# A change to a kernel

A Trainium2 kernel in raw Bass. Each change is traced through the code before it is run; then its result is given, and at the end why.

## The inputs

From the reference program:

~~~python
kernel_name = 'mk_prb_d1_jaxref_r8_1aa76d'
_drawn_inputs = setup_inputs
def setup_inputs(seed: int=0):
    np.random.seed(seed)
    _w = jnp.asarray
    def _L0_attn_setup():
        import jax, jax.numpy as jnp
        import numpy as np
        NUM_HEADS = 32
        NUM_KV_HEADS = 8
        HEAD_DIM = 128
        key = jax.random.key(seed)
        ks = jax.random.split(key, 5)
        B, S, H = (2, 256, 512)
        Dq = NUM_HEADS * HEAD_DIM
        Dkv = NUM_KV_HEADS * HEAD_DIM
        return {'hidden_states': jax.random.normal(ks[0], (B, S, H), jnp.float32), 'w_q': jax.random.normal(ks[1], (H, Dq), jnp.float32) * 0.02, 'w_k': jax.random.normal(ks[2], (H, Dkv), jnp.float32) * 0.02, 'w_v': jax.random.normal(ks[3], (H, Dkv), jnp.float32) * 0.02, 'w_o': jax.random.normal(ks[4], (Dq, H), jnp.float32) * 0.02}
    _L0_attn_in = _L0_attn_setup()
    def _L0_ffn_setup():
        import jax, jax.numpy as jnp
        import numpy as np
        TOP_K = 2
        key = jax.random.key(seed)
        k0, k1, k2 = jax.random.split(key, 3)
        B, S, D, H, E = (4, 256, 512, 512, 8)
        sc = 1.0 / np.sqrt(D).astype(np.float32)
        x = jax.random.normal(k0, (B, S, D), dtype=jnp.float32)
        W_gate = jax.random.normal(k1, (D, E), dtype=jnp.float32) * sc
        b_gate = jnp.zeros((E,), dtype=jnp.float32)
        W_e = jax.random.normal(k2, (E, D, H), dtype=jnp.float32) * sc
        b_e = jnp.zeros((E, H), dtype=jnp.float32)
        return {'x': x, 'W_gate': W_gate, 'b_gate': b_gate, 'W_e': W_e, 'b_e': b_e}
    _L0_ffn_in = _L0_ffn_setup()
    _d = {'L0_attn_hidden_states': _L0_attn_in['hidden_states'], 'L0_attn_w_q': _L0_attn_in['w_q'], 'L0_attn_w_k': _L0_attn_in['w_k'], 'L0_attn_w_v': _L0_attn_in['w_v'], 'L0_attn_w_o': _L0_attn_in['w_o'], 'L0_ffn_W_gate': _L0_ffn_in['W_gate'], 'L0_ffn_b_gate': _L0_ffn_in['b_gate'], 'L0_ffn_W_e': _L0_ffn_in['W_e'], 'L0_ffn_b_e': _L0_ffn_in['b_e']}
    _x0 = _d['L0_attn_hidden_states']
    _d['L0_attn_hidden_states'] = jax.random.normal(jax.random.fold_in(jax.random.key(seed), 1), (4, 512, 512), dtype=_x0.dtype)
    del _x0
    return _d
def setup_inputs(seed=0):
    import zlib
    import numpy as np
    out = dict(_drawn_inputs(seed))
    spreads = {'L0_ffn_b_gate': (0.0, 0.1), 'L0_ffn_b_e': (0.0, 0.1)}
    factors = {'L0_attn_w_q': 4.961, 'L0_attn_w_k': 4.986}
    for name, (base, spread) in spreads.items():
        noise = np.random.default_rng([zlib.crc32(name.encode()), seed]).standard_normal(out[name].shape)
        drawn = base * np.exp(spread * noise) if base else spread * noise
        out[name] = jnp.asarray(drawn.astype(out[name].dtype))
    for name, factor in factors.items():
        out[name] = (out[name] * factor).astype(out[name].dtype)
    return out
~~~

## The kernel

This version passes the check below. Parts that the changes do not touch are left out, as marked.

~~~python
from contextlib import ExitStack
import concourse.bass as bass
from concourse import mybir
ALU = mybir.AluOpType
ACT = mybir.ActivationFunctionType
AX_X = mybir.AxisListType.X
F32 = mybir.dt.float32
F16 = mybir.dt.float16
I32 = mybir.dt.int32
U32 = mybir.dt.uint32
ABSMAX = bass.bass_isa.ReduceOp.absmax
P = 128
HEAD = 128
# ... lines 14 to 17 left out
HI, LO = 0, 1
PARTS = ((HI, HI), (HI, LO), (LO, HI))
def attention_moe(nc, x, w_q, w_k, w_v, w_o, w_gate, b_gate, w_e, b_e, out):
    B, S, D = x.shape
    T = B * S
    NT = T // P
    KT = D // P
    NKV = w_k.shape[1] // HEAD
    NQ = w_q.shape[1] // HEAD
    R = NQ // NKV
    NE = w_gate.shape[1]
    QT = S // P
    NIT = NKV * B
    NH = NIT * R
    NS = (TOP * T + NE * (P - 1)) // P
    RING = 3
# ... lines 34 to 44 stand in the diff
            return where.enter_context(nc.sbuf_tensor(name, shape, dt))
        def pb(name, shape, dt):
            return ctx.enter_context(nc.psum_tensor(name, shape, dt))
        def sem(name):
            return ctx.enter_context(nc.semaphore(name))
        acc = sb("acc", [P, NT, D], F32)
        xt = sb("xt", [P, 2, KT, T], F16)
        wst = sb("wst", [P, 1280], F32)
        wst_q = wst[:, 0:512].rearrange("p (k c) -> p k c", k=KT)
# ... lines 54 to 56 left out
        wring = sb("wring", [P, 12288], F16)
        wq = wring[:, 0:8192].rearrange("p (h s k c) -> p h s k c", h=2 * R, s=2, k=KT)
        wk = wring[:, 8192:10240].rearrange("p (h k s c) -> p h k s c", h=2, k=KT, s=2)
        wv = wring[:, 10240:12288].rearrange("p (h k s c) -> p h k s c", h=2, k=KT, s=2)
        ident = sb("ident", [P, P], F16)
# ... lines 62 to 77 left out
        be = sb("be", [P, NE, D], F32, early)
# ... lines 79 to 109 left out
        before = sb("before", [P, P], F16, early)
# ... lines 111 to 125 left out
        hot_tile = sb("hot_tile", [P, 4, NS], F16, early)
# ... lines 127 to 131 left out
        epow = sb("epow", [P, NE + 1], F32, early)
        einv = sb("einv", [P, NE + 1], F32, early)
        escale = sb("escale", [P, NE + 1], F32, early)
        eundo = sb("eundo", [P, NE + 1], F32, early)
# ... lines 136 to 141 stand in the diff
        ps_split = sb("ps_split", [P, 2, 2, CAUSAL], F16)
        pT = sb("pT", [P, 2, 2, CAUSAL], F16)
        oT = sb("oT", [P, 2, R, 2, S], F16)
        rowmax = sb("rowmax", [P, 2, QT], F32)
# ... lines 146 to 157 stand in the diff
        be_loaded = sem("be_loaded")
        scan_loaded = sem("scan_loaded")
        first_loaded = sem("first_loaded")
        w_loaded = sem("w_loaded")
        stored = sem("stored")
        consts = sem("consts")
# ... lines 164 to 203 left out
        w_ready = sem("w_ready")
        q_filled, q_hi, q_ready = sem("q_filled"), sem("q_hi"), sem("q_ready")
        k_filled, k_hi, k_ready = sem("k_filled"), sem("k_hi"), sem("k_ready")
        v_filled, v_hi, v_ready = sem("v_filled"), sem("v_hi"), sem("v_ready")
        s_filled = sem("s_filled")
        s_masked = sem("s_masked")
        bias_ready = sem("bias_ready")
        exp_done = sem("exp_done")
# ... lines 212 to 218 stand in the diff
        out_v = out.rearrange("b (t p) d -> b p t d", p=P)
        wq_v = w_q.rearrange("(k p) c -> p k c", p=P)
        wk_v = w_k.rearrange("(k p) c -> p k c", p=P)
        wv_v = w_v.rearrange("(k p) c -> p k c", p=P)
        wo_v = w_o.rearrange("(h p) n -> p h n", p=P)
        xrows = nc.dram_tensor("xrows", [T, 2 * D], F16, kind="Internal").ap()
# ... lines 225 to 230 left out
        FIRST = [(scan[:, 512 * i:512 * (i + 1)].rearrange("p (k c) -> p k c", k=KT), view[:, :, h * HEAD:(h + 1) * HEAD],
                  dst, m)
# ... lines 233 to 237 left out
        PIECES = [(3, 0, 4, 1, 0), (4, None, None, None, 1), (None, None, None, None, 2)]
        NP = len(PIECES)
# ... lines 240 to 242 left out
        def _(sp):
            for b in range(B):
                sp.dma_start(acc[:, b * QT:(b + 1) * QT, :], x_v[b]).then_inc(x_loaded[b], 16)
            sp.dma_start(wg32[:, :, :], w_gate.rearrange("(k p) e -> p k e", p=P)).then_inc(gate_loaded, 16)
            sp.dma_start(bg[:, :], b_gate.partition_broadcast(P)).then_inc(gate_loaded, 16)
# ... lines 248 to 252 left out
            for t in range(NT):
                sp.wait_ge(xlo_done, t + 1)
                sp.dma_start(xrows[t * P:(t + 1) * P, :],
                             xs[:, t % 4].rearrange("p s d -> p (s d)")).then_inc(xrow_stored[t % 4], 16)
                if t in (10, 12):
                    e = 6 + (t - 10) // 2
                    sp.wait_ge(we_done, e - 5)
                    load_expert(e)
            sp.wait_ge(we_done, 6)
            sp.dma_start(be[:, :, :], b_e.partition_broadcast(P)).then_inc(be_loaded, 16)
            def load_scan(c):
                sp.wait_ge(scan_free, c + 1)
                for i, (view, n) in enumerate(scan_v):
                    sp.dma_start(scanned(i), view[:, bass.ds(c * n, n)]).then_inc(scan_loaded, 16)
            def store_y(u, k):
                sp.wait_ge(relu_done, RING * u + k + 1)
                sp.dma_start(yrows[bass.ds((RING * u + k) * P, P), :], y[:, k, :]).then_inc(y_free[k], 16)
# ... lines 270 to 275 left out
            sp.wait_ge(scan_free, SCANS + 1)
            for where, src, _, _ in FIRST:
                sp.dma_start(where, src).then_inc(first_loaded, 16)
            def load_piece(q, kv, o):
                if q is not None:
                    sp.dma_start(wst_q, wq_v[:, :, bass.ds(q * HEAD, HEAD)]).then_inc(w_loaded, 16)
                if kv is not None:
                    block, col = bass.ds(kv % KT, 1), bass.ds((kv // R) * HEAD, HEAD)
                    sp.dma_start(wst_k, wk_v[:, block, col]).then_inc(w_loaded, 16)
                    sp.dma_start(wst_v, wv_v[:, block, col]).then_inc(w_loaded, 16)
                sp.dma_start(wst_o, wo_v[:, bass.ds(o, 1), :]).then_inc(w_loaded, 16)
            load_piece(PIECES[0][0], PIECES[0][2], PIECES[0][4])
            for k in range(RING):
                store_y(NS // RING - 1, k)
# ... lines 290 to 300 stand in the diff
            for t in range(QT):
                sp.wait_ge(out_added, QT * (NIT - 1) + t + 1)
                sp.dma_start(out_v[B - 1][:, t, :], acc[:, (B - 1) * QT + t, :]).then_inc(stored, 16)
            sp.wait_ge(stored, 16 * (B - 1 + QT))
        @block.gpsimd
        def _(pool):
            pool.memset(ident[:, :], 0.0).then_inc(consts, 1)
            pool.memset(causal[:, :], 0.0).then_inc(consts, 1)
            pool.wait_ge(consts, 2)
            pool.affine_select(out=ident[:, :], in_=ident[:, :], compare_op=ALU.not_equal, fill=1.0, base=0,
                               pattern=[[-1, P]], channel_multiplier=1).then_inc(consts, 1)
            pool.affine_select(out=causal[:, S - P:S], in_=causal[:, S - P:S], compare_op=ALU.is_ge, fill=MASKED,
                               base=0, pattern=[[-1, P]], channel_multiplier=1).then_inc(consts, 1)
            pool.iota(iota8[:, :], pattern=[[1, NE]], base=0, channel_multiplier=0,
                      allow_small_or_imprecise_dtypes=True).then_inc(consts, 1)
            pool.iota(iotap[:, :], pattern=[[1, P]], base=0, channel_multiplier=0,
                      allow_small_or_imprecise_dtypes=True).then_inc(consts, 1)
            pool.iota(iotas[:, :], pattern=[[P, NS]], base=0, channel_multiplier=0,
                      allow_small_or_imprecise_dtypes=True).then_inc(consts, 1)
            pool.iota(iotan[:, :], pattern=[[1, NS]], base=0, channel_multiplier=0,
                      allow_small_or_imprecise_dtypes=True).then_inc(consts, 1)
            pool.iota(token[:, :], pattern=[[P, NT]], base=0, channel_multiplier=1,
                      allow_small_or_imprecise_dtypes=True).then_inc(consts, 1)
            pool.memset(ones[:, :], 1.0).then_inc(consts, 1)
            pool.memset(before[:, :], 0.0).then_inc(consts, 1)
            pool.wait_ge(consts, 11)
            pool.affine_select(out=before[:, :], in_=before[:, :], compare_op=ALU.is_ge, fill=1.0, base=0,
                               pattern=[[-1, P]], channel_multiplier=1).then_inc(consts, 1)
# ... lines 329 to 332 left out
            def expert_lo(e):
                pool.wait_ge(we_scaled, e + 1)
                pool.tensor_tensor(we[:, e, LO, :], stage[e], we[:, e, HI, :], ALU.subtract).then_inc(we_done, 1)
# ... lines 336 to 368 left out
        def _(act):
# ... lines 370 to 374 left out
            def normalise(t):
# ... lines 376 to 385 left out
                act.activation(xs[:, t % 4, HI, :], xn[:, t % 2, :], ACT.Copy).then_inc(xhi_done, 1)
            def copy_xt(t):
                act.wait_ge(xt_filled, t + 1)
                act.activation(xt[:, :, :, t * P:(t + 1) * P],
                               tra[t % 2][:, :].rearrange("p (s k c) -> p s k c", s=2, k=KT),
                               ACT.Copy).then_inc(xt_done, 1)
            def expert_hi(e):
                act.wait_ge(escale_done, e // 2 + 1)
                scale = escale[:, e + 1:e + 2]
                act.activation(we[:, e, HI, :], stage[e], ACT.Copy, scale=scale).then_inc(we_hi, 1)
                act.wait_ge(we_hi, e + 1)
                act.activation(stage[e], stage[e], ACT.Copy, scale=scale).then_inc(we_scaled, 1)
            deviations(0)
            for t in range(NT):
# ... lines 400 to 404 left out
                if t == 7:
                    act.wait_ge(escale_done, 1)
                    act.activation(wg[:, HI], wg32[:, :, :], ACT.Copy, scale=escale[:, 0:1]).then_inc(wghi_done, 1)
# ... lines 408 to 412 left out
            def copy_xg(u, k):
                i = RING * u + k
                act.wait_ge(xg_filled, i + 1)
                act.activation(xgT[:, k], xbank[k].rearrange("p (s k c) -> p s k c", s=2, k=KT),
                               ACT.Copy).then_inc(xgT_free, 1)
# ... lines 418 to 431 left out
            def first_high(i):
                where, _, dst, m = FIRST[i]
                act.activation(dst(HI), where, ACT.Copy, scale=wscale[:, m:m + 1]).then_inc(first_hi, 1)
            def weights_hi(piece, q, kv, o):
                if q is not None:
                    act.activation(wq[:, bass.ds(q % (2 * R), 1), HI], wst_q, ACT.Copy, scale=wscale[:, 0:1])
                if kv is not None:
                    group, block = bass.ds((kv // R) % 2, 1), bass.ds(kv % KT, 1)
                    act.activation(wk[:, group, block, HI], wst_k, ACT.Copy, scale=wscale[:, 1:2])
                    act.activation(wv[:, group, block, HI], wst_v, ACT.Copy, scale=wscale[:, 2:3])
                act.activation(wo[:, bass.ds(o % (2 * R), 1), HI], wst_o, ACT.Copy,
                               scale=wscale[:, 3:4]).then_inc(w_hi, 1)
            def q_high(bank, h, slot):
                act.wait_ge(q_filled, h + 1)
                act.activation(qT[:, slot, HI, :], gen[bank][:, :], ACT.Copy).then_inc(q_hi, 1)
            def k_high(bank, it):
# ... lines 448 to 456 stand in the diff
                    a = SCORE_AT[i]
                    row = pr[:, slot, a:a + P * (i + 1)]
                    last = act.activation(row, row, ACT.Exp, bias=negmax[:, slot, i:i + 1],
                                          scale=score_scale[:, 0:1], accum_out=rowsum[:, slot, i:i + 1])
                last.then_inc(exp_done, 1)
            def prologue_piece_hi(i):
                if i:
# ... lines 464 to 479 stand in the diff
            act.wait_ge(first_loaded, 16 * len(FIRST))
            for i in range(len(FIRST)):
                first_high(i)
            for k in range(RING):
# ... lines 484 to 490 stand in the diff
                prologue_piece_hi(i)
            def pair(it, first=False, last=False):
                for r in range(R):
# ... lines 494 to 511 stand in the diff
                        weights_hi(it + NP, it + 5, it + 5, it + 3)
            pair(0, first=True)
            with act.Fori(1, NIT - 1) as it:
                pair(it)
            pair(NIT - 1, last=True)
            o_high(NH - 1, NIT - 1, R - 1)
        @block.vector
        def _(dve):
            chain = [0]
            def link(ins):
                chain[0] += 1
                ins.then_inc(dve_chain, 1)
# ... lines 524 to 538 left out
            def stats(b):
                tiles = range(b * QT, (b + 1) * QT)
                dve.wait_ge(x_loaded[b], 16)
                for t in tiles:
                    ins = dve.bn_stats(bn[:, t % QT, :], acc[:, t, :])
                link(ins)
                for t in tiles:
                    ins = dve.bn_aggr(mv[:, t, :], bn[:, t % QT, :])
                ins.then_inc(stats_done, 1)
# ... lines 548 to 553 left out
            def low(t):
                dve.wait_ge(xhi_done, t + 1)
                dve.tensor_tensor(xs[:, t % 4, LO, :], xn[:, t % 2, :], xs[:, t % 4, HI, :],
                                  ALU.subtract).then_inc(xlo_done, 1)
            def expert_max(e):
                dve.wait_ge(we_loaded[e], 16)
                ins = dve.tensor_reduce(emax[:, e + 1:e + 2], stage[e], AX_X, ALU.max, apply_absolute_value=True)
                if e % 2:
                    ins.then_inc(emax_done, 1)
# ... lines 563 to 569 left out
            for t in range(NT):
# ... lines 571 to 583 left out
                if t == 7:
                    dve.wait_ge(wghi_done, 1)
                    dve.scalar_tensor_tensor(out=wg[:, LO], in0=wg32[:, :, :], scalar=escale[:, 0:1], in1=wg[:, HI],
                                             op0=ALU.mult, op1=ALU.subtract).then_inc(wg_done, 1)
# ... lines 588 to 592 left out
            for t in range(NT):
                ins = dve.max(top8[:, t, :], logits[:, t, :])
            link(ins)
            for t in range(NT):
                ins = dve.max_index(top8i[:, t, :], top8[:, t, :], logits[:, t, :])
            link(ins)
            link(dve.tensor_copy(top2[:, :, :], top8i[:, :, 0:TOP]))
            dve.wait_ge(consts, 12)
# ... lines 601 to 639 left out
            dve.tensor_copy(source[:, :], gen[0][:, 0:NS]).then_inc(routed, 1)
            dve.memset(carrier[:, 1, 1:2], 0.0).then_inc(ybank_free, RING)
            def scan_max(c):
                dve.wait_ge(scan_loaded, 64 * (c + 1))
                for i in range(4):
                    ins = dve.tensor_reduce(wmax[:, i, bass.ds(c, 1)], scanned(i), AX_X, ALU.max,
                                            apply_absolute_value=True)
                ins.then_inc(scan_free, 1)
# ... lines 648 to 679 left out
            def first_low(i):
                where, _, dst, m = FIRST[i]
                dve.wait_ge(first_hi, i + 1)
                lower(dst(LO), where, dst(HI), m).then_inc(first_ready, 1)
            def weights_lo(piece, q, kv, o):
# ... lines 685 to 695 left out
                lower(a[:, :, LO].rearrange("p e n -> p (e n)"), wst_o,
                      a[:, :, HI].rearrange("p e n -> p (e n)"), 3).then_inc(w_ready, 1)
            def add_ffn(it, first):
                if not first:
                    dve.wait_ge(out_added, QT * (it - 1) + 2)
# ... lines 701 to 703 left out
            def mask_rows(h, slot, fills=(0, 1, 2)):
                if not (isinstance(h, int) and h < 2) and 0 in fills:
                    dve.wait_ge(p_split, h - 1)
                for u in fills:
                    tiles = SCORE_FILLS[u]
                    dve.wait_ge(s_filled, 3 * h + u + 1)
                    dve.memset(carrier[:, slot, u:u + 1], 0.0)
                    at = 0
# ... lines 712 to 718 stand in the diff
                    ins.then_inc(s_masked, 1)
                if 2 not in fills:
                    return
                dve.wait_ge(s_masked, 3 * h + 3)
                dve.tensor_scalar(negmax[:, slot, :], rowmax[:, slot, :], neg_score_scale[:, 0:1], None,
                                  ALU.mult).then_inc(bias_ready, 1)
            def split_hi(h, slot):
# ... lines 726 to 732 stand in the diff
                    ins = dve.tensor_scalar(ps_split[:, slot, HI, a:a + w], pr[:, slot, a:a + w],
                                            rinv[:, slot, i:i + 1], None, ALU.mult)
                ins.then_inc(p_hi, 1)
            def split_lo(h, slot):
                dve.wait_ge(p_hi, h + 1)
                for i in range(QT):
                    a, w = SCORE_AT[i], P * (i + 1)
                    ins = dve.scalar_tensor_tensor(out=ps_split[:, slot, LO, a:a + w], in0=pr[:, slot, a:a + w],
                                                   scalar=rinv[:, slot, i:i + 1], in1=ps_split[:, slot, HI, a:a + w],
                                                   op0=ALU.mult, op1=ALU.subtract)
                ins.then_inc(p_split, 1)
            def q_low(bank, h, slot):
                dve.wait_ge(q_hi, h + 1)
                dve.tensor_tensor(qT[:, slot, LO, :], gen[bank][:, :], qT[:, slot, HI, :],
                                  ALU.subtract).then_inc(q_ready, 1)
            def k_low(bank, it):
                dve.wait_ge(k_hi, it + 1)
# ... lines 750 to 757 stand in the diff
                dve.tensor_tensor(o[:, :, LO], att[r % 2][:, :].unsqueeze(1), o[:, :, HI], ALU.subtract).then_inc(o_ready, 1)
            def add_out(bank, it, t):
                dve.wait_ge(out_filled, QT * it + t + 1)
                a = acc[:, bass.ds((it % B) * QT + t, 1), :].rearrange("p e n -> p (e n)")
                dve.scalar_tensor_tensor(out=a, in0=gen[bank][:, :], scalar=out_scale[:, 0:1], in1=a,
                                         op0=ALU.mult, op1=ALU.add).then_inc(out_added, 1)
            for i in range(len(FIRST)):
                first_low(i)
            for k in range(RING):
# ... lines 767 to 773 stand in the diff
            split_lo(0, 0)
            for i in range(NP):
                weights_lo(i, PIECES[i][0], PIECES[i][2], PIECES[i][4])
            def pair(it, first=False, last=False):
                for r in range(R):
                    n = it * R + r
                    scores = not (last and r >= 2)
                    more = not (last and r == R - 1)
                    if scores:
                        mask_rows(n + 2, r % 2, (0, 1))
                    if more:
                        split_hi(n + 1, (r + 1) % 2)
                    if r == 3 and not first:
                        dve.wait_ge(ffn_added, it + 1)
                        add_out(OUT_BANK[2], it - 1, 2)
                    if r != 3 and not (last and r >= 1):
# ... lines 790 to 805 stand in the diff
                        add_out(OUT_BANK[1], it - 1, 1)
                    if r == 2:
                        add_ffn(it, first)
                    if r == 3 and not last:
                        weights_lo(it + NP, it + 5, it + 5, it + 3)
                    if r == 3 and not first:
                        add_out(OUT_BANK[3], it - 1, 3)
            pair(0, first=True)
            with dve.Fori(1, NIT - 1) as it:
                pair(it)
# ... lines 816 to 822 stand in the diff
                n = len(pairs)
                for i, (stat, mov) in enumerate(pairs):
                    for m, (a, b) in enumerate(PARTS):
                        ins = pe.matmul(dst, stat(a), mov(b), start=(i == 0 and m == 0),
                                        stop=(i == n - 1 and m == len(PARTS) - 1))
                return ins
            pe.wait_ge(consts, 12)
            def gate(t):
                pe.wait_ge(xt_done, t + 1)
                for k in range(KT):
                    for a in (HI, LO):
                        for b in (HI, LO):
                            ins = pe.matmul(gen[0][:, t * NE:(t + 1) * NE], xt[:, a, k, t * P:(t + 1) * P], wg[:, b, k, :],
                                            start=(k == 0 and a == HI and b == HI),
                                            stop=(k == KT - 1 and a == LO and b == LO))
                return ins
            for t in range(NT):
# ... lines 840 to 843 left out
                for s in (HI, LO):
                    for k in range(KT):
                        c = (s * KT + k) * P
                        ins = pe.transpose(tra[t % 2][:, c:c + P], xs[:, t % 4, s, k * P:(k + 1) * P], ident[:, :])
                ins.then_inc(xt_filled, 1)
                if t == NT // 2:
                    pe.wait_ge(wg_done, 1)
                if t >= NT // 2:
                    gate(2 * t - NT)
                    ins = gate(2 * t - NT + 1)
            ins.then_inc(gate_filled, 1)
# ... lines 855 to 858 left out
            for t in range(NT):
                ins = pe.matmul(gen[1][:, (t + 1) * NE:width], ones[:, :],
                                chosen[:, t:t + 1, :].broadcast_to([P, NT - t, NE]),
                                start=False, stop=(t == NT - 1), skip_group_check=True)
            ins.then_inc(rank_filled, 1)
# ... lines 864 to 867 left out
            def slot_rows(u, k):
# ... lines 869 to 871 left out
                for c in range(2 * KT):
                    ins = pe.transpose(xbank[k][:, c * P:(c + 1) * P], xg[:, k, c * P:(c + 1) * P], ident[:, :])
                ins.then_inc(xg_filled, 1)
# ... lines 875 to 894 left out
            def tokens(part, k, it, lo=0, n=S):
                return xt[:, part, k, bass.ds((it % B) * S + lo, n)]
            def fill_q(bank, h, it, r):
                w = bass.ds(((it // B) % 2) * R + r, 1)
                products(gen[bank][:, :], [(lambda a, k=k: wq[:, w, a, k, :], lambda b, k=k: tokens(b, k, it))
                                           for k in range(KT)]).then_inc(q_filled, 1)
            def fill_k(bank, it):
                w = bass.ds((it // B) % 2, 1)
                products(gen[bank][:, :], [(lambda a, k=k: wk[:, w, k, a, :], lambda b, k=k: tokens(b, k, it))
# ... lines 904 to 950 stand in the diff
                    pe.wait_ge(o_ready, R * it + R)
                w = (it // B) % 2
                products(gen[bank][:, :],
                         [(lambda a, r=r: oT[:, bass.ds(it % 2, 1), r, a, t * P:(t + 1) * P],
                           lambda b, r=r: wo[:, bass.ds(w * R + r, 1), b, :]) for r in range(R)]).then_inc(out_filled, 1)
            pe.wait_ge(first_ready, 1)
            fill_k(0, 0)
# ... lines 958 to 969 stand in the diff
                for r in range(R):
                    n = it * R + r
                    if r == 2 and not last:
                        pe.wait_ge(k_ready, it + 2)
                    if not (last and r >= 2):
                        fill_scores(n + 2, r % 2, (0, 1))
# ... lines 976 to 1034 stand in the diff
    import numpy as _np
    import concourse.bacc as _bacc
    from concourse import mybir as _mybir
    from concourse.bass_utils import run_bass_kernel_spmd as _run
# ... lines 1039 to 1049 left out
~~~

## The check

Each version is built for the chip and then run in the instruction-level simulator with its race detector on. The run must end, and the outputs must be finite and agree with the reference within bounds. A version can fail by a data race, a semaphore race, a deadlock, NaN or inf, wrong values, a read of memory that it has not written, or a refusal by the build. The simulator fills memory that was never written with NaN and refuses most reads of bytes that still belong to an earlier tile.

## Change 1, to the kernel above

~~~diff
--- before.py
+++ after.py
@@ -34,11 +34,9 @@
     SCANS = 16
     EARLY_SCANS = 4
     assert (P, KT, R, QT, B, NE, NS % RING, NS // RING - 1 + EARLY_SCANS) == (128, 4, 4, 4, 4, 8, 0, SCANS)
-    SCORE_AT = {3: 0, 2: 512, 0: 896, 1: 1024}
+    SCORE_AT = [P * i * (i + 1) // 2 for i in range(QT)]
     SCORE_FILLS = ((3,), (2, 0), (1,))
     CAUSAL = P * QT * (QT + 1) // 2
-    PT_AT = {0: 0, 1: 512, 3: 896, 2: 1024}
-    PT_FILL = 1024
     ctx = ExitStack()
     with ctx:
         def sb(name, shape, dt, where=ctx):
@@ -136,6 +134,7 @@
         early.close()
         wo = sb("wo", [P, 2 * R, 2, D], F16)
         kT = sb("kT", [P, 2, S], F16)
+        vT = sb("vT", [P, 2, S], F16)
         vs = sb("vs", [P, 2, QT, HEAD], F16)
         qT = sb("qT", [P, 2, 2, S], F16)
         pr = sb("pr", [P, 2, CAUSAL], F32)
@@ -146,12 +145,12 @@
         negmax = sb("negmax", [P, 2, QT], F32)
         rowsum = sb("rowsum", [P, 2, QT], F32)
         rinv = sb("rinv", [P, 2, QT], F32)
-        gen = [pb(f"gen{i}", [P, 512], F32) for i in range(2)]
-        sco = [pb(f"sco{i}", [P, 512], F32) for i in range(2)]
-        tra = [pb(f"tra{i}", [P, 1024], F16) for i in range(2)]
+        gen = [pb(f"gen{i}", [P, 512], F32) for i in range(3)]
+        sco = [pb(f"sco{i}", [P, 512], F32) for i in range(3)]
         att = [pb(f"att{i}", [P, 512], F32) for i in range(2)]
-        ybank = [sco[0], sco[1], att[0]]
-        xbank = [tra[0][:, :], tra[1][:, :], att[1][:, :].bitcast(F16)]
+        tra = [sco[i][:, :].bitcast(F16) for i in range(2)]
+        ybank = sco
+        xbank = [bank[:, :].bitcast(F16) for bank in (gen[2], att[0], att[1])]
         x_loaded = [sem(f"x_loaded{b}") for b in range(B)]
         gate_loaded = sem("gate_loaded")
         we_loaded = [sem(f"we_loaded{e}") for e in range(NE)]
@@ -212,7 +211,9 @@
         rinv_done = sem("rinv_done")
         p_hi = sem("p_hi")
         p_split = sem("p_split")
-        pt_filled, pt_ready = sem("pt_filled"), sem("pt_ready")
+        pt_ready = [sem(f"pt_ready{i}") for i in range(2)]
+        vs_ready = sem("vs_ready")
+        sp_steps = sem("sp_steps")
         o_filled, o_hi, o_ready = sem("o_filled"), sem("o_hi"), sem("o_ready")
         out_filled, out_added = sem("out_filled"), sem("out_added")
         x_v = x.rearrange("b (t p) d -> b p t d", p=P)
@@ -290,11 +291,36 @@
             for i in range(1, NP):
                 sp.wait_ge(w_ready, i)
                 load_piece(PIECES[i][0], PIECES[i][2], PIECES[i][4])
-            sp.wait_ge(w_ready, NP)
-            load_piece(5, 5, 3)
+            def transpose_p(h, slot):
+                sp.wait_ge(p_split, h + 1)
+                sp.sem_inc(sp_steps, 1)
+                if not (isinstance(h, int) and h < 2):
+                    sp.wait_ge(o_filled, h - 1)
+                    sp.sem_inc(sp_steps, 1)
+                sp.dma_start(pT[:, slot].rearrange("p s (b c) -> p (s b) c", c=P),
+                             ps_split[:, slot].rearrange("p s c -> p (s c)"), transpose=True).then_inc(pt_ready[slot], 16)
+            def transpose_v(it):
+                sp.wait_ge(v_ready, it + 1)
+                sp.sem_inc(sp_steps, 1)
+                if not (isinstance(it, int) and it == 0):
+                    sp.wait_ge(o_filled, R * it)
+                    sp.sem_inc(sp_steps, 1)
+                sp.dma_start(vs[:, :, :, :].rearrange("p s t d -> p (s t) d"),
+                             vT[:, :, :].rearrange("p s c -> p (s c)"), transpose=True).then_inc(vs_ready, 16)
+            def pair(it, last=False):
+                for r in range(R):
+                    if not (last and r == R - 1):
+                        transpose_p(it * R + r + 1, (r + 1) % 2)
+                    if r == 0:
+                        transpose_v(it)
+                    if r == 0 and not last:
+                        sp.wait_ge(w_ready, it + NP)
+                        load_piece((it + 5) % NQ, (it + 5) % NQ, (it + 3) % NQ)
+            transpose_p(0, 0)
+            pair(0)
             with sp.Fori(1, NIT - 1) as it:
-                sp.wait_ge(w_ready, it + NP)
-                load_piece((it + 5) % NQ, (it + 5) % NQ, (it + 3) % NQ)
+                pair(it)
+            pair(NIT - 1, last=True)
             for b in range(B - 1):
                 sp.wait_ge(out_added, QT * (NIT - B + b + 1))
                 sp.dma_start(out_v[b], acc[:, b * QT:(b + 1) * QT, :]).then_inc(stored, 16)
@@ -448,9 +474,10 @@
                 act.wait_ge(k_filled, it + 1)
                 act.activation(kT[:, HI, :], gen[bank][:, :], ACT.Copy).then_inc(k_hi, 1)
             def v_high(bank, it):
+                if not (isinstance(it, int) and it == 0):
+                    act.wait_ge(vs_ready, 16 * it)
                 act.wait_ge(v_filled, it + 1)
-                act.activation(vs[:, HI], gen[bank][:, :].rearrange("p (t d) -> p t d", t=QT),
-                               ACT.Copy).then_inc(v_hi, 1)
+                act.activation(vT[:, HI, :], gen[bank][:, :], ACT.Copy).then_inc(v_hi, 1)
             def exps(h, slot):
                 act.wait_ge(bias_ready, h + 1)
                 for i in range(QT):
@@ -464,16 +491,6 @@
                     act.wait_ge(w_ready, i)
                 act.wait_ge(w_loaded, 16 * sum(PIECE_DMAS[:i + 1]))
                 weights_hi(i, PIECES[i][0], PIECES[i][2], PIECES[i][4])
-            def pt_copies(h, slot, fills):
-                for u in fills:
-                    act.wait_ge(pt_filled, 3 * h + u + 1)
-                    bank = tra[(3 * slot + u) % 2]
-                    if u < 2:
-                        src, dst = bank[:, :], pT[:, slot, u, 0:PT_FILL]
-                    else:
-                        w = CAUSAL - PT_FILL
-                        src, dst = bank[:, 0:2 * w].rearrange("p (s c) -> p s c", s=2), pT[:, slot, :, PT_FILL:CAUSAL]
-                    act.activation(dst, src, ACT.Copy).then_inc(pt_ready, 1)
             def o_high(h, it, r):
                 act.wait_ge(o_filled, h + 1)
                 act.activation(oT[:, bass.ds(it % 2, 1), r, HI, :], att[r % 2][:, :], ACT.Copy).then_inc(o_hi, 1)
@@ -484,7 +501,7 @@
                 act.wait_ge(y_free[k], 16 * (NS // RING + 1))
             k_high(0, 0)
             for h in range(3):
-                q_high((1, 0, 1)[h], h, h % 2)
+                q_high((1, 2, 0)[h], h, h % 2)
                 if h < 2:
                     exps(h, h)
             for i in range(NP):
@@ -494,18 +511,16 @@
                     n = it * R + r
                     if r != 3 and not (last and r >= 1):
                         q_high(Q_BANK[r], n + 3, (r + 1) % 2)
-                    pt_copies(n, r % 2, (0, 1))
                     if r == 1 and not last:
-                        k_high(1, it + 1)
+                        k_high(K_BANK, it + 1)
                     if r == 3 and not last:
                         q_high(Q_BANK[r], n + 3, (r + 1) % 2)
+                    if r == 0:
+                        v_high(V_BANK, it)
                     if not (first and r == 0):
                         o_high(n - 1, it if r else it - 1, (r - 1) % R)
-                    pt_copies(n, r % 2, (2,))
                     if not (last and r >= 2):
                         exps(n + 2, r % 2)
-                    if r == 0:
-                        v_high(1, it)
                     if r == 2 and not last:
                         act.wait_ge(k_filled, it + 2)
                         act.wait_ge(w_loaded, 16 * sum(PIECE_DMAS) + 64 * it + 64)
@@ -712,7 +727,7 @@
                     for i in tiles:
                         w = P * (i + 1)
                         a = SCORE_AT[i]
-                        ins = dve.tensor_tensor_reduce(pr[:, slot, a:a + w], sco[(3 * slot + u) % 2][:, at:at + w],
+                        ins = dve.tensor_tensor_reduce(pr[:, slot, a:a + w], sco[u][:, at:at + w],
                                                        causal[:, S - w:S], 1.0, LOWEST, ALU.add, ALU.max,
                                                        rowmax[:, slot, i:i + 1])
                         at += w
@@ -726,7 +741,7 @@
                 dve.wait_ge(exp_done, h + 1)
                 dve.reciprocal(rinv[:, slot, :], rowsum[:, slot, :]).then_inc(rinv_done, 1)
                 if not (isinstance(h, int) and h < 2):
-                    dve.wait_ge(pt_filled, 3 * h - 3)
+                    dve.wait_ge(pt_ready[slot], 8 * (h - slot))
                 dve.wait_ge(rinv_done, h + 1)
                 for i in range(QT):
                     a, w = SCORE_AT[i], P * (i + 1)
@@ -750,8 +765,7 @@
                 dve.tensor_tensor(kT[:, LO, :], gen[bank][:, :], kT[:, HI, :], ALU.subtract).then_inc(k_ready, 1)
             def v_low(bank, it):
                 dve.wait_ge(v_hi, it + 1)
-                dve.tensor_tensor(vs[:, LO].rearrange("p t d -> p (t d)"), gen[bank][:, :],
-                                  vs[:, HI].rearrange("p t d -> p (t d)"), ALU.subtract).then_inc(v_ready, 1)
+                dve.tensor_tensor(vT[:, LO, :], gen[bank][:, :], vT[:, HI, :], ALU.subtract).then_inc(v_ready, 1)
             def o_low(h, it, r):
                 dve.wait_ge(o_hi, h + 1)
                 o = oT[:, bass.ds(it % 2, 1), r]
@@ -767,7 +781,7 @@
                 dve.wait_ge(y_free[k], 16 * (NS // RING + 1))
             k_low(0, 0)
             for h in range(3):
-                q_low((1, 0, 1)[h], h, h % 2)
+                q_low((1, 2, 0)[h], h, h % 2)
                 if h < 2:
                     mask_rows(h, h)
             split_hi(0, 0)
@@ -790,16 +804,16 @@
                         q_low(Q_BANK[r], n + 3, (r + 1) % 2)
                     if scores:
                         mask_rows(n + 2, r % 2, (2,))
+                    if r == 0:
+                        v_low(V_BANK, it)
                     if more:
                         split_lo(n + 1, (r + 1) % 2)
                     if r == 1 and not last:
-                        k_low(1, it + 1)
+                        k_low(K_BANK, it + 1)
                     if r == 3 and not last:
                         q_low(Q_BANK[r], n + 3, (r + 1) % 2)
                     if not (first and r == 0):
                         o_low(n - 1, it if r else it - 1, (r - 1) % R)
-                    if r == 0:
-                        v_low(1, it)
                     if r == 1 and not first:
                         add_out(OUT_BANK[0], it - 1, 0)
                     if r == 2 and not first:
@@ -816,7 +830,7 @@
             pair(NIT - 1, last=True)
             o_low(NH - 1, NIT - 1, R - 1)
             for t in range(QT):
-                add_out(t % 2, NIT - 1, t)
+                add_out(TAIL_BANK[t], NIT - 1, t)
         @block.tensor
         def _(pe):
             def products(dst, pairs):
@@ -904,47 +918,38 @@
                                            for k in range(KT)]).then_inc(k_filled, 1)
             def fill_v(bank, it):
                 w = bass.ds((it // B) % 2, 1)
-                for t in range(QT):
-                    ins = products(gen[bank][:, t * HEAD:(t + 1) * HEAD],
-                                   [(lambda a, k=k: tokens(a, k, it, t * P, P), lambda b, k=k: wv[:, w, k, b, :])
-                                    for k in range(KT)])
-                ins.then_inc(v_filled, 1)
+                products(gen[bank][:, :], [(lambda a, k=k: wv[:, w, k, a, :], lambda b, k=k: tokens(b, k, it))
+                                           for k in range(KT)]).then_inc(v_filled, 1)
             def fill_scores(h, slot, fills=(0, 1, 2)):
                 if 0 in fills:
                     pe.wait_ge(q_ready, h + 1)
                 for u in fills:
                     tiles = SCORE_FILLS[u]
-                    if not (isinstance(h, int) and 3 * h + u < 2):
-                        pe.wait_ge(s_masked, 3 * h + u - 1)
+                    if not (isinstance(h, int) and h == 0):
+                        pe.wait_ge(s_masked, 3 * h + u - 2)
                     at = 0
                     for i in tiles:
                         w = P * (i + 1)
-                        ins = products(sco[(3 * slot + u) % 2][:, at:at + w],
+                        ins = products(sco[u][:, at:at + w],
                                        [(lambda a: qT[:, slot, a, i * P:(i + 1) * P], lambda b: kT[:, b, 0:w])])
                         at += w
                     ins.then_inc(s_filled, 1)
-            def transpose_p(h, slot, fills):
-                if 0 in fills:
-                    pe.wait_ge(p_split, h + 1)
-                for u in fills:
-                    if not (isinstance(h, int) and 3 * h + u < 2):
-                        pe.wait_ge(pt_ready, 3 * h + u - 1)
-                    for part, j in ((u, 0), (u, 1), (u, 3)) if u < 2 else ((HI, 2), (LO, 2)):
-                        for i in range(j, QT):
-                            a = SCORE_AT[i] + j * P
-                            c = PT_AT[j] % PT_FILL + (i - j) * P + (part * 2 * P if u == 2 else 0)
-                            ins = pe.transpose(tra[(3 * slot + u) % 2][:, c:c + P], ps_split[:, slot, part, a:a + P],
-                                               ident[:, :])
-                    ins.then_inc(pt_filled, 1)
             def fill_o(h, slot):
-                pe.wait_ge(pt_ready, 3 * h + 3)
+                pe.wait_ge(pt_ready[slot], 8 * (h - slot + 2))
                 if not (isinstance(h, int) and h < 2):
                     pe.wait_ge(o_ready, h - 1)
+                def blocks(part, j, lo, n):
+                    if n == 1:
+                        return pT[:, slot, part, SCORE_AT[lo] + j * P:SCORE_AT[lo] + (j + 1) * P]
+                    step = SCORE_AT[lo + 1] - SCORE_AT[lo]
+                    rows = pT[:, slot, part, SCORE_AT[lo]:SCORE_AT[lo] + 2 * step].rearrange("p (i c) -> p i c", i=2)
+                    return rows[:, :, j * P:(j + 1) * P]
                 for j in range(QT):
-                    w = S - j * P
                     for m, (a, b) in enumerate(PARTS):
-                        ins = pe.matmul(att[slot][:, j * P:S], vs[:, a, j, :], pT[:, slot, b, PT_AT[j]:PT_AT[j] + w],
-                                        start=(j == 0 and m == 0), stop=(j == QT - 1 and m == len(PARTS) - 1))
+                        for lo, n in {0: ((0, 2), (2, 2)), 1: ((1, 1), (2, 2)), 2: ((2, 2),), 3: ((3, 1),)}[j]:
+                            ins = pe.matmul(att[slot][:, lo * P:(lo + n) * P], vs[:, a, j, :], blocks(b, j, lo, n),
+                                            start=(j == 0 and m == 0 and lo == 0), stop=(j == lo + n - 1 and m == len(PARTS) - 1),
+                                            skip_group_check=True)
                 ins.then_inc(o_filled, 1)
             def fill_out(bank, it, t):
                 if t == 0:
@@ -958,12 +963,12 @@
             pe.wait_ge(first_ready, 2)
             fill_q(1, 0, 0, 0)
             pe.wait_ge(first_ready, 3)
+            fill_q(2, 1, 0, 1)
             pe.wait_ge(k_ready, 1)
-            fill_q(0, 1, 0, 1)
             pe.wait_ge(ybank_free, NS + RING)
             fill_scores(0, 0)
             pe.wait_ge(first_ready, 5)
-            fill_q(1, 2, 0, 2)
+            fill_q(0, 2, 0, 2)
             fill_scores(1, 1)
             pe.wait_ge(w_ready, 1)
             def pair(it, first=False, last=False):
@@ -976,59 +981,42 @@
                     if r == 1:
                         pe.wait_ge(w_ready, NIT - 1 + NP if last else it + NP)
                     if r == 3 and not first:
-                        if last:
-                            pe.wait_ge(v_ready, NIT)
-                        else:
-                            pe.wait_ge(q_ready, n + 3)
-                        fill_out(1, it - 1, 2)
+                        pe.wait_ge(out_added, QT * (it - 1) + 1)
+                        fill_out(OUT_BANK[2], it - 1, 2)
                     if r != 3 and not (last and r >= 1):
-                        if r == 2:
-                            pe.wait_ge(k_ready, it + 2)
-                        else:
-                            pe.wait_ge(q_ready, n + 3)
                         fill_q(Q_BANK[r], n + 3, it + (r > 0), (r + 3) % R)
+                    if r == 0:
+                        pe.wait_ge(s_masked, 3 * (n + 2) + 1)
+                        fill_v(V_BANK, it)
                     if not (last and r >= 2):
                         fill_scores(n + 2, r % 2, (2,))
-                    transpose_p(n, r % 2, (0, 1))
                     if r == 1 and not last:
-                        pe.wait_ge(v_ready, it + 1)
-                        fill_k(1, it + 1)
+                        fill_k(K_BANK, it + 1)
                     if r == 3 and not last:
-                        if first:
-                            pe.wait_ge(q_ready, n + 2)
-                        else:
-                            pe.wait_ge(out_added, QT * (it - 1) + 2)
                         fill_q(Q_BANK[r], n + 3, it + 1, (r + 3) % R)
                     if not (first and r == 0):
                         if r == 1:
-                            pe.wait_ge(v_ready, it + 1)
+                            pe.wait_ge(vs_ready, 16 * (it + 1))
                         fill_o(n - 1, (r + 1) % 2)
-                    transpose_p(n, r % 2, (2,))
-                    if r == 0:
-                        if first:
-                            pe.wait_ge(q_ready, 3)
-                        else:
-                            pe.wait_ge(q_ready, n + 4)
-                        fill_v(1, it)
-                    if r == 1 and not first:
-                        pe.wait_ge(q_ready, NH if last else n + 4)
-                        fill_out(0, it - 1, 0)
-                    if r == 2 and not first:
-                        pe.wait_ge(out_added, QT * (it - 1) + 1)
-                        fill_out(0, it - 1, 1)
+                    if r in (1, 2) and not first:
+                        fill_out(OUT_BANK[r - 1], it - 1, r - 1)
                     if r == 3 and not first:
                         pe.wait_ge(out_added, QT * (it - 1) + 3)
-                        fill_out(1, it - 1, 3)
+                        fill_out(OUT_BANK[3], it - 1, 3)
             pair(0, first=True)
             with pe.Fori(1, NIT - 1) as it:
                 pair(it)
             pair(NIT - 1, last=True)
             fill_o(NH - 1, 1)
             for t in range(QT):
-                pe.wait_ge(out_added, QT * (NIT - 1) + t - 1)
-                fill_out(t % 2, NIT - 1, t)
-Q_BANK = (0, 0, 1, 0)
-OUT_BANK = (0, 0, 1, 1)
+                if t >= 2:
+                    pe.wait_ge(out_added, QT * (NIT - 1) + t - 2)
+                fill_out(TAIL_BANK[t], NIT - 1, t)
+Q_BANK = (0, 2, 2, 2)
+K_BANK = 0
+V_BANK = 1
+OUT_BANK = (1, 0, 1, 1)
+TAIL_BANK = (2, 0, 1, 2)
 _INS = ['L0_attn_hidden_states', 'L0_attn_w_q', 'L0_attn_w_k', 'L0_attn_w_v', 'L0_attn_w_o', 'L0_ffn_W_gate',
         'L0_ffn_b_gate', 'L0_ffn_W_e', 'L0_ffn_b_e']
 def kernel(**inputs):
~~~

### Trace

1. Hunks in order.
- `SCORE_AT` becomes [0,128,384,768]; `PT_AT` and `PT_FILL` go.
- `vT` is added, [P,2,512] F16, 2 KiB per partition.
- PSUM becomes gen×3, sco×3, att×2. `tra` views sco0/1, `ybank` is sco, `xbank` is gen2/att0/att1.
- Semaphores: `pt_ready[2]`, `vs_ready`, `sp_steps` in; `pt_filled` out.
- SP gains `transpose_p` and `transpose_v` (DMA transposes) and loads pieces inside `pair`.
- ACT: `v_high` writes vT, `pt_copies` goes, banks and order change.
- DVE: `sco[u]`, the `pt_ready[slot]` wait, `v_low` to vT, `TAIL_BANK`.
- PE: `fill_v` gives V transposed, `fill_scores` uses three banks, PE transposes go, `fill_o` reads pT in blocks, gen-bank waits change.
- Constants: Q_BANK (0,2,2,2), K 0, V 1, OUT (1,0,1,1), TAIL (2,0,1,2).

2. PSUM size and aliases. 3+3+2 is 8 banks, the whole memory. `tra` on sco0/1 is last read by `copy_xt`. PE's last `gate(NT-1)` waits `xt_done` NT before any expert matmul writes ybank, so that reuse is ordered. gen2 as `xbank[0]` is read by `copy_xg`, which increments `xgT_free`, and is then written by `fill_q(2, 1, 0, 1)`. PE's expert matmuls consume xgT, so they must follow that increment, but their wait is left out. sco is protected by `pe.wait_ge(ybank_free, NS + RING)` before `fill_scores(0, 0)`. Whether left-out routing lines touch sco or att is not visible.

3. Space. vT adds 2 KiB after `early.close()`. The total cannot be formed. Late buffers shift onto other early bytes, but ACT and DVE wait every `y_free[k]` before their prologue writes to them, and SP's transposes follow `p_split`, which follows those waits.

4. Transpose operands. The source `ps_split[:, slot]` is [128, 2560] F16 and the destination is [128, 20, 128]: block b holds the transpose of columns 128b onward. The source is fully written, since widths 128+256+384+512 = 1280 per part. The Trainium skill (DMA page) wants HWDGE, a 2-byte dtype, an SBUF destination, partitions a multiple of 16 and 32-byte alignment. SP, F16 and 128 meet the first four; part and slot sizes are multiples of 32 bytes, while the base address depends on the allocator. All printed transposes are on SP, so the two-stream corruption does not arise from them. vT [128,1024] into vs [128,8,128] has the same form.

5. Does `fill_o` read the right blocks? pT holds tile i, key block j at SCORE_AT[i]+128j. For lo=0, n=2, step is 128 and columns 0 and 128 are read: tiles 0 and 1, j=0. For lo=2, step is 384, the slice is 384:1152, and rows start at 384 and 768: right for j=0,1,2. j=1, lo=1 gives 256:384. j=3 gives 1152:1280. Each j covers tiles j to 3 once. A 3-D moving operand into a 2-D output also occurs in the rank matmul.

6. Written bits: only j=0, m=0, lo=0 has start. It clears the whole bank. The next matmul on columns 256:512 finds clear bits and overwrites; later ones add. A stop occurs at j=1 on columns 128:256, and others follow in the bank. The PSUM page of the Trainium skill gives stop no effect, and `skip_group_check=True` is set. Values are right.

7. V: lhsT wv[D,d], moving tokens[D,512] gives V transposed [d,token], with the three PARTS kept. The transpose gives vs[token, part, t, d], as `vs[:, a, j, :]` expects.

8. `pt_ready[slot]`: head h is transfer (h-slot)/2+1 of its slot, so 16 times that is 8(h-slot+2), the `fill_o` wait. h=0: 16; h=65: 8·66=528, transfer 33; h=127: 1024. `split_hi` waits 8(h-slot), meaning h-2 has read ps_split. `transpose_p(h)` waits `o_filled` h-1, so `fill_o(h-2)` has read pT. Only one transfer per semaphore is in flight: h+2 follows `fill_o(h)`, which waited for h.

9. vs and vT: `transpose_v(it)` waits `v_ready` it+1 and `o_filled` 4it, hence heads through 4it-1 have used vs. `v_high` waits `vs_ready` 16it before overwriting vT, and `v_low` follows `v_hi`. PE at r=1 waits 16(it+1) before `fill_o(4it)`. Closed.

10. sco: fill f=3h+u reuses the bank of f-3 and waits `s_masked` f-2. h=1 waits 1,2,3; h=127 waits 379,380,381. Widths are 512, 384+128 and 256, which fit.

11. gen0: r0 `fill_q`, r1 `fill_k`, r2 out 1.
- `fill_k` follows q of head 4it+3, and r1's `fill_scores` waits `q_ready` 4it+4.
- Out 1 follows k, and r2 waits `k_ready` it+2. In the last pair it follows q NH-1, waited at r1 by `q_ready` NH.
- The next r0 q follows out 1, covered by r3's `out_added` +3.
- it=0: q 3 follows q 2, and `fill_scores(2)` waits 3. In the prologue, q 2 follows `k_ready` 1.

12. gen2: heads 4it+4, +5, +6 at r1, r2, r3. The scores at the start of each round wait exactly the count of the preceding head in gen2: `q_ready` 4it+3 at r0, 4it+5 at r2, 4it+6 at r3. The first reuse follows q 1, waited in `fill_scores(1)`.

13. gen1: V at r0, out 0 at r1, out 2 and out 3 at r3. Is V ordered after the previous pair's out 3, given only `s_masked` 3(n+2)+1? DVE issues `add_out(OUT_BANK[3], ...)` at the end of the previous pair, then the mask that raises that count. VectorE is strict FIFO, per the tensor-engine page of the Trainium skill; the DVE page's warning concerns a dependent read on the same engine, and the mask is also followed through a semaphore. The increment rides on a later completed op, so the bank reader has finished. Out 0 follows V through `vs_ready`; out 2 waits +1, out 3 waits +3.

14. Tail: t=0 in gen2 (all q ready), t=1 in gen0 (old out 1 covered by +3), t=2 in gen1 waits 4(NIT-1), the old out 3, and t=3 in gen2 waits one more. ACT and DVE banks match: prologue (1,2,0), `TAIL_BANK` on both sides.

15. Deadlock: in round r0 SP waits `p_split` 4it+2 and `o_filled` 4it. PE's `fill_o(4it-1)` in r0 needs `pt_ready` of head 4it-1, issued in the previous pair, and DVE's `split_hi(4it+1)` needs the same transfer. `w_ready` it+3 comes from the previous pair's `weights_lo` (3 at it=0). SP can then issue V's transpose and the load before PE r1 and ACT r2 need them. DVE's r0 `v_low` precedes `split_lo`, and PE fills V before scores part 2, matching. In the prologue no PE wait needs q 2 before `fill_scores(1, 1)`. No cycle.

16. Loads: it=0 gives (5,5,3) as the removed line did; iterations through NIT-2 give 64 each, the ACT wait 64·it+64. `kT` is overwritten at r1 only after all scores of head 4it+3, issued before `fill_k`. `sp_steps` is only incremented, with no wait to race.

17. Weighing. No printed line gives a race, a cycle or a wrong index. The riskiest new access is SP's write of pT over `fill_o(h-2)`'s reads, closed by `sp.wait_ge(o_filled, h - 1)`; the gen1 reuse by V is next, closed by the `s_masked` wait. What remains is the builder's acceptance of the multi-block transpose, its alignment and the free space. The forecast is a pass.

Verdict before the run: it passes the check (chance of passing: 77 in 100).

### Result

The version passed the check.

## Why change 1 passed

A near version failed with a semaphore race:

~~~text
SemaphoreRace: DVE (I-1859) waits for semaphore $183 pt_ready >= 16, which can be met by SP (I-201) (incremented it to 16) and also by SP (I-204) (incremented it to 32): on hardware the wait may pass after either.
~~~

From that version to this one (the hunks that bear on the fault; 10 others are left out):

~~~diff
--- before.py
+++ after.py
@@ -211,5 +212,7 @@
         p_hi = sem("p_hi")
         p_split = sem("p_split")
-        pt_ready = sem("pt_ready")
+        pt_ready = [sem(f"pt_ready{i}") for i in range(2)]
+        vs_ready = sem("vs_ready")
+        sp_steps = sem("sp_steps")
         o_filled, o_hi, o_ready = sem("o_filled"), sem("o_hi"), sem("o_ready")
         out_filled, out_added = sem("out_filled"), sem("out_added")
@@ -290,16 +293,25 @@
                 load_piece(PIECES[i][0], PIECES[i][2], PIECES[i][4])
             def transpose_p(h, slot):
-                in_loop = not isinstance(h, int)
-                split, used = (sp.snap(h + 1), sp.snap(h - 1)) if in_loop else (h + 1, h - 1)
-                sp.wait_ge(consts, 12)
-                sp.wait_ge(p_split, split)
-                if in_loop or h >= 2:
-                    sp.wait_ge(o_filled, used)
+                sp.wait_ge(p_split, h + 1)
+                sp.sem_inc(sp_steps, 1)
+                if not (isinstance(h, int) and h < 2):
+                    sp.wait_ge(o_filled, h - 1)
+                    sp.sem_inc(sp_steps, 1)
                 sp.dma_start(pT[:, slot].rearrange("p s (b c) -> p (s b) c", c=P),
-                             ps_split[:, slot].rearrange("p s c -> p (s c)"), transpose=True).then_inc(pt_ready, 16)
+                             ps_split[:, slot].rearrange("p s c -> p (s c)"), transpose=True).then_inc(pt_ready[slot], 16)
+            def transpose_v(it):
+                sp.wait_ge(v_ready, it + 1)
+                sp.sem_inc(sp_steps, 1)
+                if not (isinstance(it, int) and it == 0):
+                    sp.wait_ge(o_filled, R * it)
+                    sp.sem_inc(sp_steps, 1)
+                sp.dma_start(vs[:, :, :, :].rearrange("p s t d -> p (s t) d"),
+                             vT[:, :, :].rearrange("p s c -> p (s c)"), transpose=True).then_inc(vs_ready, 16)
             def pair(it, last=False):
                 for r in range(R):
                     if not (last and r == R - 1):
                         transpose_p(it * R + r + 1, (r + 1) % 2)
+                    if r == 0:
+                        transpose_v(it)
                     if r == 0 and not last:
                         sp.wait_ge(w_ready, it + NP)
@@ -729,5 +742,5 @@
                 dve.reciprocal(rinv[:, slot, :], rowsum[:, slot, :]).then_inc(rinv_done, 1)
                 if not (isinstance(h, int) and h < 2):
-                    dve.wait_ge(pt_ready, 16 * (h - 1))
+                    dve.wait_ge(pt_ready[slot], 8 * (h - slot))
                 dve.wait_ge(rinv_done, h + 1)
                 for i in range(QT):
@@ -927,5 +936,5 @@
                     ins.then_inc(s_filled, 1)
             def fill_o(h, slot):
-                pe.wait_ge(pt_ready, 16 * (h + 1))
+                pe.wait_ge(pt_ready[slot], 8 * (h - slot + 2))
                 if not (isinstance(h, int) and h < 2):
                     pe.wait_ge(o_ready, h - 1)
~~~

The weakest place is the completion count of the P transposes. `transpose_p(1, 1)` waits only for `p_split` 2, so it can be in flight together with `transpose_p(0, 0)`. The near version put both on one `pt_ready`, and `split_hi` of head 2 waited `dve.wait_ge(pt_ready, 16 * (h - 1))`, that is 16. The message names that wait and two SP increments, to 16 and to 32. These are likely the transposes of heads 0 and 1.

The rule comes from the message, and the Trainium skill's DMA page agrees: two DMAs in flight on one semaphore can fill each other's count, so 16 does not prove that head 0 has landed. `ps_split` could then be overwritten while it is still being read.

The passing version increments `pt_ready[slot]`. Slot 0 carries heads 0, 2, 4, and head 2 waits 8·(2−0) = 16, which only head 0 can supply. Transfer h+2 waits `sp.wait_ge(o_filled, h - 1)` evaluated at h+2, hence `fill_o(h)`, which itself waited `8 * (h - slot + 2)`. So no two transfers of one slot overlap. `vs_ready` is safe likewise: the next V transpose needs `o_filled` R·it, which follows PE's wait of 16·it.

The trace in hindsight. Step 8 decided it: it derived 8(h−slot) and 8(h−slot+2), recounted as 528 for h=65 and 1024 for h=127, and stated that only one transfer per semaphore is in flight. That is the property the near version lacked. Step 2 rested partly on left-out lines for the xgT wait and the routing banks, and step 3 could not form the space total. The result settles, for the build and simulator, the doubts of steps 4 and 17 about the multi-block transpose, its alignment and the free space. Behaviour on a chip was not run.

To carry over. When DMAs into alternating slots replace engine copies, check whether a second transfer can be in flight before the first one's count is waited for. If it can, and a wait counts only the first transfer, give each slot its own semaphore, and let each slot's next transfer follow a wait on its previous one.
